# A change to a kernel

A Trainium2 kernel in raw Bass for eight cores. Each change is traced through the code before it is run; then its result is given, and at the end why.

## The inputs

From the reference program:

~~~python
kernel_name = 'mk_seq_preln_d1_jaxref_1024_676e24'
def setup_inputs(seed: int = 0):
    np.random.seed(seed)
    _w = jnp.asarray
    def _L0_attn_setup():
        import jax, jax.numpy as jnp
        import numpy as np
        key = jax.random.key(seed)
        k1, k2, k3 = jax.random.split(key, 3)
        B, S, D, N = (2, 2048, 1024, 16)
        H = D // N
        x = jax.random.normal(k1, (B, S, D), dtype=jnp.float32)
        W_qkv = jax.random.normal(k2, (N, D, 3 * H), dtype=jnp.float32) / np.sqrt(D).astype(np.float32)
        W_out = jax.random.normal(k3, (N, H, D), dtype=jnp.float32) / np.sqrt(D).astype(np.float32)
        return {'x': x, 'W_qkv': W_qkv, 'W_out': W_out}
    _L0_attn_in = _L0_attn_setup()
    def _L0_ffn_setup():
        import jax, jax.numpy as jnp
        import numpy as np
        B, S, D = (4, 2048, 1024)
        N_EXPERTS, EXPERT_SIZE = (16, 256)
        WIDTH = N_EXPERTS * EXPERT_SIZE
        key = jax.random.key(seed)
        k_x, k_w1, k_w2, k_g = jax.random.split(key, 4)
        x = jax.random.normal(k_x, (B, S, D), dtype=jnp.float32)
        w1 = jax.random.normal(k_w1, (D, WIDTH), dtype=jnp.float32) / np.sqrt(D).astype(np.float32)
        b1 = jnp.zeros((WIDTH,), dtype=jnp.float32)
        w2 = jax.random.normal(k_w2, (WIDTH, D), dtype=jnp.float32) / np.sqrt(WIDTH).astype(np.float32)
        b2 = jnp.zeros((D,), dtype=jnp.float32)
        return {'x': x, 'w1': w1, 'b1': b1, 'w2': w2, 'b2': b2}
    _L0_ffn_in = _L0_ffn_setup()
    _d = {
        "L0_attn_x": _L0_attn_in["x"],
        "L0_attn_W_qkv": _L0_attn_in["W_qkv"],
        "L0_attn_W_out": _L0_attn_in["W_out"],
        "L0_ffn_w1": _L0_ffn_in["w1"],
        "L0_ffn_b1": _L0_ffn_in["b1"],
        "L0_ffn_w2": _L0_ffn_in["w2"],
        "L0_ffn_b2": _L0_ffn_in["b2"],
    }
    _x0 = _d["L0_attn_x"]
    _d["L0_attn_x"] = jax.random.normal(jax.random.fold_in(jax.random.key(seed), 1), (8, 2048, 1024), dtype=_x0.dtype)
    del _x0
    return _d
~~~

## The kernel

This version passes the check below. Lines that stand in the diff are not repeated here, as marked.

~~~python
import numpy as np
from contextlib import ExitStack
import concourse.bass as bass
import concourse.mybir as mybir
from concourse.bass_utils import run_bass_kernel_spmd
F32 = mybir.dt.float32
BF16 = mybir.dt.bfloat16
AF = mybir.ActivationFunctionType
ALU = mybir.AluOpType
AP = bass.AP
S = 2048
D = 1024
NH = 16
HD = 64
NPAIR = NH // 2
TC = 16
DC = 8
W1N = 4096
NWW = 32
TF = 512
NG = S // TF
EPS = 1e-5
# ... lines 23 to 60 stand in the diff
    w2_d = nc.dram_tensor("w2", [W1N, D], F32, kind="ExternalInput")
    b2_d = nc.dram_tensor("b2", [1, D], F32, kind="ExternalInput")
    identf_d = nc.dram_tensor("identf", [128, 128], F32, kind="ExternalInput")
    maskd_d = nc.dram_tensor("maskd", [128, 128], F32, kind="ExternalInput")
    y_d = nc.dram_tensor("y", [S, D], F32, kind="ExternalOutput")
    w1b_d = nc.dram_tensor("w1b", [8, 128, DC * 512], BF16, kind="Internal")
    w2b_d = nc.dram_tensor("w2b", [128, NWW * D], BF16, kind="Internal")
    with ExitStack() as ctx:
        def sb(name, shape, dt):
            return ctx.enter_context(nc.sbuf_tensor(name, shape, dt))
        def sem(name):
            return ctx.enter_context(nc.semaphore(name))
        x_sb = sb("x_sb", [128, TC, D], F32)
        lnf_sb = sb("lnf_sb", [128, DC, S], BF16)
        wstage = sb("wstage", [128, 8, 1024], BF16)
        identb = sb("identb_sb", [128, 128], BF16)
        maskd = sb("maskd_sb", [128, 128], BF16)
# ... lines 78 to 100 stand in the diff
        lnf2_sb = sb("lnf2_sb", [128, 2, DC, TF], BF16)
        arena = ctx.enter_context(nc.psum_tensor([128, 8, 512], F32))
        AR = 8 * 512
        def bankap(b, n=512, row0=0, rows=128):
            return AP(arena, row0 * AR + b * 512, [[AR, rows], [1, n]])
        def w2ap(ww, col):
            if ww < 16:
                return AP(lnf_sb, ww * D + col, [[16 * D, 128], [1, 512]])
            return AP(w2hi_sb, (ww - 16) * D + col, [[16 * D, 128], [1, 512]])
        def slotap(s, dims):
            return AP(wstage, s * 1024, [[8 * 1024, 128]] + dims)
        x_in = [sem(f"x_in{i}") for i in range(4)]
# ... lines 113 to 119 stand in the diff
        b2_in, y_out = sem("b2_in"), sem("y_out")
        pe_wb, pe_tp, pe_v, pe_qk = sem("pe_wb"), sem("pe_tp"), sem("pe_v"), sem("pe_qk")
        pe_s, pe_pv = sem("pe_s"), sem("pe_pv")
        pe_f1, pe_f2 = sem("pe_f1"), sem("pe_f2")
        act_sd, act_lnf, act_v = sem("act_sd"), sem("act_lnf"), sem("act_v")
# ... lines 125 to 133 stand in the diff
                    e.wait_ge(x_in[q - 1], 16)
                e.dma_start(
                    AP(x_sb, q * 4 * D, [[TC * D, 128], [D, 4], [1, D]]),
                    AP(x_d, q * 4 * 128 * D, [[D, 128], [128 * D, 4], [1, D]]),
                ).then_inc(x_in[q], 16)
            e.dma_start(b1c_sb[:, :], b1_d.ap()).then_inc(b1_in, 16)
            def w1_load(n):
                e.dma_start(
                    slotap(4 * (n % 2), [[1, DC * 512]]),
                    AP(w1b_d, (n % 8) * 128 * DC * 512, [[DC * 512, 128], [1, DC * 512]]),
                ).then_inc(w1b_in[n % 2], 16)
            e.wait_ge(w1_cast, 16 * 8)
            for n in range(2):
                e.wait_ge(pe_qk, 48 + 16 * n)
                w1_load(n)
# ... lines 149 to 155 stand in the diff
                    AP(w2b_d, i * 8 * D, [[NWW * D, 128], [1, 8 * D]]),
                ).then_inc(w2b_in[i], 16)
            for g in range(NG):
                for n in range(8 * g + 2, min(8 * g + 10, 8 * NG)):
                    e.wait_ge(pe_f1, 4 * (n - 2) + 4)
                    w1_load(n)
                for i in range(8 * g, 8 * g + 8):
                    e.wait_ge(dve_y, i + 1)
                    e.dma_start(
                        AP(y_d, (i // 2) * 128 * D + 512 * (i % 2), [[D, 128], [1, 512]]),
                        x_sb[:, i // 2, 512 * (i % 2):512 * (i % 2) + 512],
                    ).then_inc(y_out, 16)
            e.wait_ge(b1_in, 16)
            for i in range(4):
                e.wait_ge(x_in[i], 16)
                e.wait_ge(w2b_in[i], 16)
            for i in range(2):
                e.wait_ge(w1b_in[i], 16 * 16)
            e.wait_ge(y_out, 16 * 8 * NG)
        def gpsimd(e):
            e.dma_start(identb[:, :], identf_d.ap()).then_inc(cst_in, 16)
            e.dma_start(maskd[:, :], maskd_d.ap()).then_inc(mask_in, 16)
            for k in range(4):
                if k == 0:
                    e.wait_ge(x_in[0], 16)
                e.dma_start(
                    slotap(2 * k, [[1024, 2], [1, 1024]]),
                    AP(wout_d, k * 256 * D, [[D, 128], [128 * D, 2], [1, D]]),
                ).then_inc(wout_in[k], 16)
# ... lines 185 to 215 stand in the diff
                e.tensor_add(x_sb[:, c, :], x_sb[:, c, :], WB_sb[:, :]).then_inc(pool_b2)
            e.wait_ge(cst_in, 16)
            e.wait_ge(mask_in, 16)
            e.wait_ge(w1_cast, 16 * 8)
            e.wait_ge(w2_cast, 16 * 8)
            for i in range(4):
# ... lines 222 to 227 stand in the diff
                for dc in range(DC):
                    mm = e.matmul(
                        AP(arena, bank * 512 + dc * 128, [[AR, 128], [1, 128]]),
                        lntm_sb[:, buf, dc * 128:(dc + 1) * 128], identb[:, :],
                        start=True, stop=True, skip_group_check=True)
# ... lines 233 to 240 stand in the diff
                    e.wait_ge(act_v, c - 1)
                for h in range(2):
                    for dc in range(DC):
                        if c == 0 and h == 0:
                            e.wait_ge(wv_in[dc], 16)
                        mm = e.matmul(
                            bankap(4 + 2 * (c % 2) + h),
                            lnf_sb[:, dc, c * 128:(c + 1) * 128],
                            wstage[:, dc, h * 512:(h + 1) * 512],
# ... lines 250 to 280 stand in the diff
                            AP(arena, (bank + h) * 512 + off, [[AR, 128], [1, 128]]),
# ... lines 282 to 299 stand in the diff
            for kc in range(DC):
                if kc % 2 == 0:
                    e.wait_ge(wout_in[kc // 2], 16)
                for h in range(2):
                    mm = e.matmul(
                        bankap(6 + h), ones_sb[:, 0:128],
                        wstage[:, kc, h * 512:(h + 1) * 512],
                        start=(kc == 0), stop=(kc == DC - 1), skip_group_check=True)
                if kc % 2 == 1:
                    mm.then_inc(pe_wb)
            e.wait_ge(cst_in, 16)
            for c in range(TC):
                e.wait_ge(dve_ln, c + 1)
                if c >= 2:
                    e.wait_ge(act_lnf, c - 1)
                transposes(c % 4, 2 * (c % 2))
                if c >= 2:
                    v_chunk(c - 2)
# ... lines 318 to 346 stand in the diff
                if t >= 2:
                    e.wait_ge(act_lnf, TC + t - 1)
                transposes(t, 4 + 2 * (t % 2))
            for g in range(NG):
                e.wait_ge(act_lnf, TC + 4 * g + 4)
                for ww in range(NWW):
                    n = NWW * g + ww
                    if ww % 4 == 0:
                        e.wait_ge(w1b_in[(n // 4) % 2], 16 * (n // 8 + 1))
                    if n >= 4:
                        e.wait_ge(dve_h1, n - 3)
                    for dc in range(DC):
                        mm = e.matmul(
                            bankap(ww % 4, TF),
                            AP(wstage, 4 * ((n // 4) % 2) * 1024 + dc * 512 + (ww % 4) * 128,
                               [[8 * 1024, 128], [1, 128]]),
                            lnf2_sb[:, g % 2, dc, :],
                            start=(dc == 0), stop=(dc == DC - 1), skip_group_check=True)
                    mm.then_inc(pe_f1)
                    if g + 1 < NG and ww in (16, 18, 20, 22):
                        t = (ww - 16) // 2
                        e.wait_ge(dve_ln, TC + 4 * (g + 1) + t + 1)
                        if t > 0:
                            e.wait_ge(act_lnf, TC + 4 * (g + 1) + t)
                        transposes(t, 4)
                for i in range(8 * g, 8 * g + 8):
                    c2, dh = (i // 2) % 4, i % 2
                    if i >= 2:
                        e.wait_ge(dve_y, i - 1)
                    for ww in range(NWW):
                        if i == 0 and ww % 8 == 0:
                            e.wait_ge(w2b_in[ww // 8], 16)
                        if i == 8 * g and ww >= 28:
                            e.wait_ge(dve_h1, NWW * g + ww + 1)
                        mm = e.matmul(
                            bankap(6 + dh), h1_sb[:, ww, 128 * c2:128 * c2 + 128],
                            w2ap(ww, 512 * dh),
                            start=(ww == 0), stop=(ww == NWW - 1), skip_group_check=True)
                    mm.then_inc(pe_f2)
        def scalar(e):
            def std(k, i0):
                e.wait_ge(dve_st, 4 * k + 4)
                e.activation(
                    AP(rsd_sb, i0 * 2, [[32, 128], [2, 4]]),
                    AP(bag_sb, i0 * 2 + 1, [[32, 128], [2, 4]]),
                    AF.Sqrt, bias=cst_sb[:, 0:1]).then_inc(act_sd)
            def lnf_evict(idx, dst, bank):
                e.wait_ge(pe_tp, idx + 1)
                e.activation(
                    dst, AP(arena, bank * 512, [[AR, 128], [128, 8], [1, 128]]),
                    AF.Identity).then_inc(act_lnf)
# ... lines 398 to 405 stand in the diff
            for c in range(TC):
                if c % 4 == 0 and c < 12:
                    std(c // 4 + 1, c + 4)
                lnf_evict(c, lnf_sb[:, :, c * 128:c * 128 + 128], 2 * (c % 2))
                if c >= 2:
# ... lines 411 to 441 stand in the diff
                    lnf_evict(
                        TC + 4 * g + t, lnf2_sb[:, g % 2, :, t * 128:t * 128 + 128],
                        4 + 2 * (t % 2) if g == 0 else 4)
        def vector(e):
            def stats(src, idx):
                pb = idx % 2
                e.drain()
                e.bn_stats(bst_sb[:, pb, 0:6], x_sb[:, src, 0:512])
                e.bn_stats(bst_sb[:, pb, 6:12], x_sb[:, src, 512:1024])
                e.drain()
                e.bn_aggr(bag_sb[:, idx, :], bst_sb[:, pb, :]).then_inc(dve_st)
            def rstd(k, i0):
                e.drain()
                e.wait_ge(act_sd, k + 1)
                e.reciprocal(
                    AP(rsd_sb, i0 * 2 + 1, [[32, 128], [2, 4]]),
                    AP(rsd_sb, i0 * 2, [[32, 128], [2, 4]])).then_inc(dve_rstd)
            def normalize(k, src, idx, buf, used):
                if used > 0:
                    e.wait_ge(pe_tp, used)
                e.drain()
                e.wait_ge(dve_rstd, k + 1)
                e.tensor_scalar(
                    lntm_sb[:, buf, :], x_sb[:, src, :],
# ... lines 466 to 504 stand in the diff
                    for c in range(4 * q, 4 * q + 4):
                        stats(c, c)
                    rstd(q, 4 * q)
                if q > 0:
                    for c in range(4 * q - 4, 4 * q):
# ... lines 510 to 548 stand in the diff
            for t in range(4):
                normalize(4, t, t, t, TC)
            e.wait_ge(b1_in, 16)
            for g in range(NG):
                i0 = 4 * ((g + 1) % 2)
                for ww in range(NWW):
                    e.wait_ge(pe_f1, NWW * g + ww + 1)
                    e.tensor_scalar(
                        h1_sb[:, ww, :], bankap(ww % 4, TF), b1c_sb[:, ww:ww + 1], 0.0,
                        op0=ALU.add, op1=ALU.max).then_inc(dve_h1)
                    if g + 1 < NG:
                        if ww in (1, 3, 5, 7):
                            t = ww // 2
                            stats(4 * (g + 1) + t, i0 + t)
                        if ww == 9:
                            rstd(5 + g, i0)
                        if ww in (11, 12, 13, 14):
                            t = ww - 11
                            normalize(5 + g, 4 * (g + 1) + t, i0 + t, t, TC + 4 * g + 4)
                for i in range(8 * g, 8 * g + 8):
                    c, dh = i // 2, i % 2
                    e.wait_ge(pe_f2, i + 1)
                    if dh == 0:
                        e.wait_ge(pool_b2, c + 1)
                    e.tensor_add(
                        x_sb[:, c, 512 * dh:512 * dh + 512], bankap(6 + dh),
                        x_sb[:, c, 512 * dh:512 * dh + 512]).then_inc(dve_y)
        with nc.Block() as block:
            block.sync(sync)
            block.gpsimd(gpsimd)
            block.tensor(tensor)
            block.vector(vector)
            block.scalar(scalar)
    return nc
def kernel(L0_attn_x, L0_attn_W_qkv, L0_attn_W_out, L0_ffn_w1, L0_ffn_b1,
# ... lines 584 to 589 stand in the diff
    w2 = np.ascontiguousarray(np.asarray(L0_ffn_w2, dtype=np.float32))
    b2 = np.ascontiguousarray(np.asarray(L0_ffn_b2, dtype=np.float32)).reshape(1, -1)
    identf = np.eye(128, dtype=np.float32)
    maskd = np.triu(np.full((128, 128), NEG, dtype=np.float32), 1)
    nc = build_program()
    in_maps = []
# ... lines 596 to 602 stand in the diff
    out = np.stack([np.asarray(r["y"]) for r in res.results], axis=0)
    return out
~~~

## The check

Each version is built for the chip and then run in the instruction-level simulator with its race detector on. The run must end, and the outputs must be finite and agree with the reference within bounds. A version can fail by a data race, a semaphore race, a deadlock, NaN or inf, wrong values, a read of memory that it has not written, or a refusal by the build. The simulator fills memory that was never written with NaN and refuses most reads of bytes that still belong to an earlier tile.

## Change 1, to the kernel above

~~~diff
--- before.py
+++ after.py
@@ -23,38 +23,21 @@
 NEG = -1e10
 STEPS = [(qb, j) for qb in range(4) for j in range(4 * qb + 4)]
 NST = len(STEPS)
-SCORE_BANK = (2, 6, 0)
-def pair_order(last):
-    front = []
-    si = kk = rc = 0
-    while si < NST:
-        if not last and rc in (11, 20, 29, 38):
-            front.append(("qk", kk, 2))
-            kk += 2
-        else:
-            front.append(("score", si, rc % 3))
-            si += 1
-        rc += 1
-    r = nse = npv = 0
-    while npv < NST:
-        if r < len(front) and nse - npv < 3:
-            yield front[r]
-            nse += front[r][0] == "score"
-            r += 1
-        else:
-            yield ("pv", npv, 0)
-            qb, j = STEPS[npv]
-            if j == 4 * qb + 3:
-                yield ("epilogue", qb, 0)
-            npv += 1
-def step_cols(si):
+NSTEP = NPAIR * NST
+FILL = [8 if j == 0 else 0 if j == 4 * qb + 3 else 1 for qb, j in STEPS]
+def step_cols(n):
+    pair, si = divmod(n, NST)
     qb, j = STEPS[si]
     qlo = max(128 * j, 512 * qb)
-    return qb, j, qlo, 512 * (qb + 1) - qlo, qlo - 512 * qb
+    return pair, qb, j, qlo, 512 * (qb + 1) - qlo, qlo - 512 * qb
+def is_last(n):
+    qb, j = STEPS[n % NST]
+    return j == 4 * qb + 3
 def build_program():
     nc = bass.Bass("TRN2", target_bir_lowering=False)
     x_d = nc.dram_tensor("x", [S, D], F32, kind="ExternalInput")
-    wqkv_d = nc.dram_tensor("wqkv", [NH, D, 3 * HD], F32, kind="ExternalInput")
+    wqk_d = nc.dram_tensor("wqk", [NPAIR, 128, DC * 256], F32, kind="ExternalInput")
+    wv_d = nc.dram_tensor("wv", [128, DC * D], F32, kind="ExternalInput")
     wout_d = nc.dram_tensor("wout", [NH, HD, D], F32, kind="ExternalInput")
     w1_d = nc.dram_tensor("w1", [D, W1N], F32, kind="ExternalInput")
     b1_d = nc.dram_tensor("b1", [128, NWW], F32, kind="ExternalInput")
@@ -78,23 +61,23 @@
         b1c_sb = sb("b1c_sb", [128, NWW], F32)
         ones_sb = sb("ones_sb", [128, 128], BF16)
         WB_sb = sb("WB_sb", [128, D], F32)
-        lntm_sb = sb("lntm_sb", [128, 4, D], BF16)
+        WBp_sb = sb("WBp_sb", [128, NPAIR, HD], F32)
+        with nc.sbuf_tensor("lntm_sb", [128, 4, D], BF16) as lntm_sb:
+            pass
+        osc_sb = sb("osc_sb", [128, 2, 1024], F32)
         bst_sb = sb("bst_sb", [128, 2, 12], F32)
         bag_sb = sb("bag_sb", [128, 16, 2], F32)
         rsd_sb = sb("rsd_sb", [128, 16, 2], F32)
-        cst_sb = sb("cst_sb", [128, 3], F32)
+        cst_sb = sb("cst_sb", [128, 1], F32)
         actx = ExitStack()
         def asb(name, shape, dt):
             return actx.enter_context(nc.sbuf_tensor(name, shape, dt))
-        v_all = asb("v_all", [128, TC, 1024], BF16)
-        vaug_h = asb("vaug_h", [128, 2, TC * 128], BF16)
+        v_all = asb("v_all", [128, TC, NPAIR, 192], BF16)
         qpair = asb("qpair", [128, 2, S], BF16)
         kpair = asb("kpair", [128, 2, S], BF16)
         p_sb = asb("p_sb", [128, 3, 1024], BF16)
-        rec_sb = asb("rec_sb", [64, 1024], F32)
-        oscr_sb = asb("oscr_sb", [128, 1024], F32)
-        onorm_sb = asb("onorm_sb", [64, 2, S], BF16)
-        tmp_sb = asb("tmp_sb", [128, TC, 64], BF16)
+        rec_sb = asb("rec_sb", [128, 512], F32)
+        t_sb = asb("t_sb", [128, TC, 128], BF16)
         actx.close()
         w2hi_sb = sb("w2hi_sb", [128, 16, D], BF16)
         h1_sb = sb("h1_sb", [128, NWW, TF], BF16)
@@ -113,7 +96,7 @@
         cst_in, mask_in, b1_in = sem("cst_in"), sem("mask_in"), sem("b1_in")
         wout_in = [sem(f"wout_in{i}") for i in range(4)]
         wv_in = [sem(f"wv_in{i}") for i in range(8)]
-        wqk_in = [sem(f"wqk_in{i}") for i in range(8)]
+        wqk_in = [sem(f"wqk_in{i}") for i in range(4)]
         w1_cast, w2_cast = sem("w1_cast"), sem("w2_cast")
         w1b_in = [sem(f"w1b_in{i}") for i in range(2)]
         w2b_in = [sem(f"w2b_in{i}") for i in range(4)]
@@ -125,9 +108,9 @@
         act_p, act_rec = sem("act_p"), sem("act_rec")
         dve_init, dve_wb, dve_st = sem("dve_init"), sem("dve_wb"), sem("dve_st")
         dve_rstd, dve_ln, dve_qk = sem("dve_rstd"), sem("dve_ln"), sem("dve_qk")
-        dve_vaug, dve_oc, dve_on = sem("dve_vaug"), sem("dve_oc"), sem("dve_on")
-        dve_perm, dve_h1, dve_y = sem("dve_perm"), sem("dve_h1"), sem("dve_y")
-        pool_b2 = sem("pool_b2")
+        dve_oc, dve_t = sem("dve_oc"), sem("dve_t")
+        dve_h1, dve_y = sem("dve_h1"), sem("dve_y")
+        pool_b2, pool_ones = sem("pool_b2"), sem("pool_ones")
         def sync(e):
             for q in range(4):
                 if q > 0:
@@ -149,7 +132,7 @@
             e.wait_ge(w2_cast, 16 * 8)
             for i in range(4):
                 if i == 2:
-                    e.wait_ge(dve_vaug, 2 * NPAIR)
+                    e.wait_ge(pe_pv, NSTEP)
                 buf = lnf_sb if i < 2 else w2hi_sb
                 e.dma_start(
                     AP(buf, (i % 2) * 8 * D, [[16 * D, 128], [1, 8 * D]]),
@@ -185,31 +168,32 @@
             for dc in range(DC):
                 e.wait_ge(pe_wb, dc // 2 + 1)
                 e.dma_start(
-                    slotap(dc, [[64, NH], [1, HD]]),
-                    AP(wqkv_d, dc * 128 * 192 + 128,
-                       [[192, 128], [D * 192, NH], [1, HD]]),
+                    slotap(dc, [[1, D]]), AP(wv_d, dc * D, [[DC * D, 128], [1, D]])
                 ).then_inc(wv_in[dc], 16)
-            for n in range(NH):
-                if n < 8:
+            e.memset(
+                AP(v_all, 64, [[TC * NPAIR * 192, 128], [192, TC * NPAIR], [1, 64]]), 1.0
+            ).then_inc(pool_ones)
+            e.wait_ge(dve_wb, 1)
+            e.dma_start(WB_sb[:, :], AP(b2_d, 0, [[0, 128], [1, D]])).then_inc(b2_in, 16)
+            for n in range(NPAIR):
+                if n == 0:
                     e.wait_ge(pe_v, TC)
-                else:
-                    e.wait_ge(pe_qk, 4 * (n - 8) + 4)
+                if n >= 4:
+                    e.wait_ge(pe_qk, 8 * (n - 4) + 8)
                 e.dma_start(
-                    slotap(n % 8, [[128, DC], [1, 128]]),
-                    AP(wqkv_d, n * D * 192, [[192, 128], [128 * 192, DC], [1, 128]]),
-                ).then_inc(wqk_in[n % 8], 16)
-                if n >= 8:
-                    k = n - 8
-                    e.dma_start(
-                        AP(w1b_d, k * 128 * DC * 512, [[DC * 512, 128], [512, DC], [1, 512]]),
-                        AP(w1_d, 512 * k, [[W1N, 128], [128 * W1N, DC], [1, 512]]),
-                    ).then_inc(w1_cast, 16)
-                    e.dma_start(
-                        AP(w2b_d, 4 * k * D, [[NWW * D, 128], [D, 4], [1, D]]),
-                        AP(w2_d, 4 * k * 128 * D, [[D, 128], [128 * D, 4], [1, D]]),
-                    ).then_inc(w2_cast, 16)
-            e.wait_ge(dve_perm, 4 * NPAIR)
-            e.dma_start(WB_sb[:, :], AP(b2_d, 0, [[0, 128], [1, D]])).then_inc(b2_in, 16)
+                    slotap(2 * (n % 4), [[1, DC * 256]]),
+                    AP(wqk_d, n * 128 * DC * 256, [[DC * 256, 128], [1, DC * 256]]),
+                ).then_inc(wqk_in[n % 4], 16)
+                if n >= 4:
+                    for k in range(2 * n - 8, 2 * n - 6):
+                        e.dma_start(
+                            AP(w1b_d, k * 128 * DC * 512, [[DC * 512, 128], [512, DC], [1, 512]]),
+                            AP(w1_d, 512 * k, [[W1N, 128], [128 * W1N, DC], [1, 512]]),
+                        ).then_inc(w1_cast, 16)
+                        e.dma_start(
+                            AP(w2b_d, 4 * k * D, [[NWW * D, 128], [D, 4], [1, D]]),
+                            AP(w2_d, 4 * k * 128 * D, [[D, 128], [128 * D, 4], [1, D]]),
+                        ).then_inc(w2_cast, 16)
             e.wait_ge(b2_in, 16)
             for c in range(TC):
                 e.wait_ge(dve_ln, TC + c + 1)
@@ -222,6 +206,7 @@
                 e.wait_ge(wout_in[i], 16)
             for i in range(8):
                 e.wait_ge(wv_in[i], 16)
+            for i in range(4):
                 e.wait_ge(wqk_in[i], 32)
         def tensor(e):
             def transposes(buf, bank):
@@ -233,8 +218,6 @@
                 mm.then_inc(pe_tp)
             def v_chunk(c):
                 e.wait_ge(act_lnf, c + 1)
-                if c == 0:
-                    e.wait_ge(dve_init, 3)
                 if c == 1:
                     e.wait_ge(dve_wb, 1)
                 if c >= 2:
@@ -250,31 +233,34 @@
                             start=(dc == 0), stop=(dc == DC - 1),
                             skip_group_check=True)
                 mm.then_inc(pe_v)
-            def qk_chunk(pair, ch):
-                n, g = 2 * pair + ch // 4, ch % 4
-                if g == 0:
-                    e.wait_ge(wqk_in[n % 8], 16 * (n // 8 + 1))
-                done = 8 * pair + ch
-                if done >= 2:
+            def qk(pair, m):
+                ch, dc = divmod(m, DC)
+                g, isk, done = ch // 2, ch % 2, 8 * pair + ch
+                if m == 0:
+                    e.wait_ge(wqk_in[pair % 4], 16 * (pair // 4 + 1))
+                if dc == 0 and done >= 2:
                     e.wait_ge(dve_qk, done - 1)
-                for dc in range(DC):
-                    mm = e.matmul(
-                        bankap(g % 2), wstage[:, n % 8, dc * 128:(dc + 1) * 128],
-                        lnf_sb[:, dc, g * 512:(g + 1) * 512],
-                        start=(dc == 0), stop=(dc == DC - 1), skip_group_check=True)
-                mm.then_inc(pe_qk)
-            def score(pair, si, bank):
-                _, j, qlo, w, off = step_cols(si)
-                pr = pair % 2
-                diag = qlo == 128 * j
+                mm = e.matmul(
+                    bankap(6 + isk),
+                    AP(wstage, (pair % 4) * 2048 + dc * 256 + isk * 128,
+                       [[8 * 1024, 128], [1, 128]]),
+                    lnf_sb[:, dc, g * 512:(g + 1) * 512],
+                    start=(dc == 0), stop=(dc == DC - 1), skip_group_check=True)
+                if dc == DC - 1:
+                    mm.then_inc(pe_qk)
+            def score(n):
+                pair, qb, j, qlo, w, off = step_cols(n)
+                pr, bank = pair % 2, 2 * (n % 2)
+                if j == 0:
+                    e.wait_ge(dve_qk, 8 * pair + 2 * qb + 2)
                 for h in range(2):
                     mm = e.matmul(
                         AP(arena, (bank + h) * 512 + off, [[AR, 128], [1, w]]),
                         kpair[h * 64:(h + 1) * 64, pr, j * 128:(j + 1) * 128],
                         qpair[h * 64:(h + 1) * 64, pr, qlo:qlo + w],
                         start=True, stop=True, skip_group_check=True)
-                if diag:
-                    if pair == 0 and si == 0:
+                if qlo == 128 * j:
+                    if n == 0:
                         e.wait_ge(mask_in, 16)
                     for h in range(2):
                         mm = e.matmul(
@@ -282,18 +268,13 @@
                             maskd[:, :], identb[:, :],
                             start=False, stop=True, skip_group_check=True)
                 mm.then_inc(pe_s)
-            def pv(pair, si):
-                qb, j, _, w, off = step_cols(si)
-                e.wait_ge(act_p, pair * NST + si + 1)
-                if j == 0:
-                    if 4 * pair + qb > 0:
-                        e.wait_ge(dve_oc, 2 * (4 * pair + qb))
-                    e.wait_ge(dve_vaug, 2 * pair + 2)
+            def pv(n):
+                pair, qb, j, _, w, off = step_cols(n)
                 for h in range(2):
                     mm = e.matmul(
                         AP(arena, (4 + h) * 512 + off, [[AR, 128], [1, w]]),
-                        vaug_h[:, h, j * 128:(j + 1) * 128],
-                        AP(p_sb, (si % 3) * 1024 + h * 512, [[3 * 1024, 128], [1, w]]),
+                        v_all[:, j, pair, 64 * h:64 * h + 128],
+                        AP(p_sb, (n % 3) * 1024 + h * 512, [[3 * 1024, 128], [1, w]]),
                         start=(j == 0), stop=(j == 4 * qb + 3), skip_group_check=True)
                 mm.then_inc(pe_pv)
             e.wait_ge(dve_init, 1)
@@ -318,29 +299,28 @@
             v_chunk(TC - 2)
             v_chunk(TC - 1)
             e.wait_ge(act_lnf, TC)
-            for ch in range(8):
-                qk_chunk(0, ch)
             e.wait_ge(act_v, TC)
-            for pair in range(NPAIR):
-                if pair == 0:
-                    free = [None, None, (dve_qk, 8)]
-                for kind, i, reg in pair_order(pair == NPAIR - 1):
-                    if kind == "score":
-                        if free[reg] is not None:
-                            e.wait_ge(*free[reg])
-                        if i == 0:
-                            e.wait_ge(dve_qk, 8 * pair + 8)
-                        score(pair, i, SCORE_BANK[reg])
-                        free[reg] = (act_p, pair * NST + i + 1)
-                    elif kind == "qk":
-                        if free[reg] is not None:
-                            e.wait_ge(*free[reg])
-                        qk_chunk(pair + 1, i)
-                        qk_chunk(pair + 1, i + 1)
-                        free[reg] = (dve_qk, 8 * pair + 8 + i + 2)
-                    elif kind == "pv":
-                        pv(pair, i)
-            e.wait_ge(act_p, NPAIR * NST)
+            for m in range(64):
+                qk(0, m)
+            score(0)
+            score(1)
+            e.wait_ge(pool_ones, 1)
+            for n in range(NSTEP):
+                pair, qb, j, _, _, _ = step_cols(n)
+                m = sum(FILL[:n % NST])
+                fill = range(m, m + FILL[n % NST]) if pair + 1 < NPAIR else ()
+                e.wait_ge(act_p, n + 1)
+                if n + 2 < NSTEP:
+                    score(n + 2)
+                if j == 0:
+                    for m in fill:
+                        qk(pair + 1, m)
+                    if n > 0:
+                        e.wait_ge(dve_oc, 2 * (4 * pair + qb))
+                pv(n)
+                if j > 0:
+                    for m in fill:
+                        qk(pair + 1, m)
             e.wait_ge(dve_oc, 8 * NPAIR)
             for t in range(4):
                 e.wait_ge(dve_ln, TC + t + 1)
@@ -398,8 +378,10 @@
             def v_evict(c):
                 e.wait_ge(pe_v, c + 1)
                 e.activation(
-                    v_all[:, c, 0:1024],
-                    AP(arena, (4 + 2 * (c % 2)) * 512, [[AR, 128], [1, 1024]]),
+                    AP(v_all, c * NPAIR * 192,
+                       [[TC * NPAIR * 192, 128], [192, NPAIR], [128, 2], [1, HD]]),
+                    AP(arena, (4 + 2 * (c % 2)) * 512,
+                       [[AR, 128], [128, NPAIR], [64, 2], [1, HD]]),
                     AF.Identity).then_inc(act_v)
             e.wait_ge(dve_init, 2)
             std(0, 0)
@@ -411,31 +393,28 @@
                     v_evict(c - 2)
             v_evict(TC - 2)
             v_evict(TC - 1)
-            for pair in range(NPAIR):
-                for kind, i, reg in pair_order(pair == NPAIR - 1):
-                    if kind == "score":
-                        _, _, _, w, off = step_cols(i)
-                        n = pair * NST + i
-                        e.wait_ge(pe_s, n + 1)
-                        if n >= 3:
-                            e.wait_ge(pe_pv, n - 2)
-                        e.activation(
-                            AP(p_sb, (i % 3) * 1024, [[3 * 1024, 128], [512, 2], [1, w]]),
-                            AP(arena, SCORE_BANK[reg] * 512 + off,
-                               [[AR, 128], [512, 2], [1, w]]),
-                            AF.Exp, scale=cst_sb[:, 1:2]).then_inc(act_p)
-                    elif kind == "epilogue":
-                        ep = 4 * pair + i
-                        e.wait_ge(dve_oc, 2 * ep + 2)
-                        if ep >= 1:
-                            e.wait_ge(dve_on, 2 * ep)
-                        e.activation(
-                            rec_sb[0:64, :], AP(oscr_sb, 64 * 1024, [[1024, 64], [1, 1024]]),
-                            AF.Ln)
-                        e.drain()
-                        e.activation(
-                            rec_sb[0:64, :], rec_sb[0:64, :],
-                            AF.Exp, scale=cst_sb[0:64, 2:3]).then_inc(act_rec)
+            def reciprocal(ep):
+                e.wait_ge(dve_oc, 2 * ep + 2)
+                if ep >= 1:
+                    e.wait_ge(dve_t, ep)
+                e.activation(rec_sb[0:64, :], osc_sb[64:128, ep % 2, 0:512], AF.Ln)
+                e.activation(rec_sb[64:128, :], osc_sb[0:64, ep % 2, 512:1024], AF.Ln)
+                e.drain()
+                e.activation(rec_sb[:, :], rec_sb[:, :], AF.Exp, scale=-1.0).then_inc(act_rec)
+            ep = 0
+            for n in range(NSTEP):
+                _, _, _, _, w, off = step_cols(n)
+                e.wait_ge(pe_s, n + 1)
+                if n >= 3:
+                    e.wait_ge(pe_pv, n - 2)
+                e.activation(
+                    AP(p_sb, (n % 3) * 1024, [[3 * 1024, 128], [512, 2], [1, w]]),
+                    AP(arena, 2 * (n % 2) * 512 + off, [[AR, 128], [512, 2], [1, w]]),
+                    AF.Exp, scale=0.125).then_inc(act_p)
+                if n >= 3 and is_last(n - 3):
+                    reciprocal(ep)
+                    ep += 1
+            reciprocal(ep)
             for g in range(NG):
                 std(4 + g, 4 * (g % 2))
                 for t in range(4):
@@ -466,39 +445,51 @@
                     bag_sb[:, idx, 0:1], rsd_sb[:, idx, 1:2],
                     op0=ALU.subtract, op1=ALU.mult).then_inc(dve_ln)
             def qk_evict(pair, ch):
-                hx, g, pr = ch // 4, ch % 4, pair % 2
+                dst = kpair if ch % 2 else qpair
+                g = ch // 2
                 e.wait_ge(pe_qk, 8 * pair + ch + 1)
                 e.tensor_copy(
-                    qpair[hx * 64:(hx + 1) * 64, pr, g * 512:(g + 1) * 512],
-                    bankap(g % 2, 512, 0, 64))
-                e.tensor_copy(
-                    kpair[hx * 64:(hx + 1) * 64, pr, g * 512:(g + 1) * 512],
-                    bankap(g % 2, 512, 64, 64)).then_inc(dve_qk)
-            def permute(pair):
-                for hx in range(2):
-                    n = 2 * pair + hx
-                    for h2 in range(2):
-                        lo, hi = h2 * 64, (h2 + 1) * 64
-                        e.drain()
+                    dst[:, pair % 2, g * 512:(g + 1) * 512], bankap(6 + ch % 2)
+                ).then_inc(dve_qk)
+            def o_copy(n):
+                pair, qb, _, _, _, _ = step_cols(n)
+                ep = 4 * pair + qb
+                e.wait_ge(pe_pv, n + 1)
+                for h in range(2):
+                    e.tensor_copy(
+                        osc_sb[:, ep % 2, h * 512:(h + 1) * 512], bankap(4 + h)
+                    ).then_inc(dve_oc)
+            def o_finish(ep):
+                pair, qb = divmod(ep, 4)
+                e.wait_ge(act_rec, ep + 1)
+                e.tensor_mul(
+                    AP(rec_sb, 0, [[512, 128], [32, 16], [1, 32]]),
+                    AP(rec_sb, 0, [[512, 128], [32, 16], [1, 32]]),
+                    AP(WBp_sb, pair * HD + 16 * qb, [[NPAIR * HD, 128], [1, 16], [0, 32]]))
+                e.drain()
+                for h in range(2):
+                    for par in range(2):
                         e.tensor_mul(
-                            tmp_sb[lo:hi, :, :],
-                            AP(onorm_sb, hx * S + h2, [[2 * S, 64], [2, TC], [32, 64]]),
-                            AP(WB_sb, 64 * n, [[D, 64], [0, TC], [1, 64]]))
-                        e.drain()
-                        e.tensor_add(
-                            x_sb[lo:hi, :, 64 * n:64 * n + 64],
-                            x_sb[lo:hi, :, 64 * n:64 * n + 64],
-                            tmp_sb[lo:hi, :, :]).then_inc(dve_perm)
+                            AP(t_sb, par * 64 * TC * 128 + h * 64 + 16 * qb,
+                               [[TC * 128, 64], [128, TC], [1, 16]]),
+                            AP(osc_sb, h * 64 * 2048 + (ep % 2) * 1024 + h * 512 + par,
+                               [[2048, 64], [2, TC], [32, 16]]),
+                            AP(rec_sb, h * 64 * 512 + par, [[512, 64], [2, TC], [32, 16]]))
+                e.drain()
+                xs = AP(x_sb, 128 * pair + 16 * qb, [[TC * D, 128], [D, TC], [64, 2], [1, 16]])
+                e.tensor_add(
+                    xs, xs,
+                    AP(t_sb, 16 * qb, [[TC * 128, 128], [128, TC], [64, 2], [1, 16]]),
+                ).then_inc(dve_t)
             e.memset(ones_sb[:, :], 1.0).then_inc(dve_init)
-            e.memset(cst_sb[:, 0:1], EPS)
-            e.memset(cst_sb[:, 1:2], 0.125)
-            e.memset(cst_sb[:, 2:3], -1.0).then_inc(dve_init)
-            e.memset(
-                AP(vaug_h, 64, [[2 * TC * 128, 128], [TC * 128, 2], [128, TC], [1, 64]]),
-                1.0).then_inc(dve_init)
+            e.memset(cst_sb[:, 0:1], EPS).then_inc(dve_init)
             e.wait_ge(pe_wb, 4)
             e.tensor_copy(
-                WB_sb[:, :], AP(arena, 6 * 512, [[AR, 128], [1, 1024]])).then_inc(dve_wb)
+                WBp_sb[0:64, :, :], AP(arena, 6 * 512, [[AR, 64], [128, NPAIR], [1, HD]]))
+            e.tensor_copy(
+                WBp_sb[64:128, :, :],
+                AP(arena, 64 * AR + 6 * 512 + 64, [[AR, 64], [128, NPAIR], [1, HD]])
+            ).then_inc(dve_wb)
             for q in range(5):
                 if q < 4:
                     e.wait_ge(x_in[q], 16)
@@ -510,39 +501,19 @@
                         normalize(q - 1, c, c, c % 4, c - 3)
             for ch in range(8):
                 qk_evict(0, ch)
-            for pair in range(NPAIR):
-                if pair == 0:
-                    e.wait_ge(act_v, TC)
-                else:
-                    e.wait_ge(pe_pv, NST * pair)
-                for hx in range(2):
-                    e.drain()
-                    e.tensor_copy(
-                        AP(vaug_h, hx * TC * 128, [[2 * TC * 128, 128], [128, TC], [1, 64]]),
-                        AP(v_all, 64 * (2 * pair + hx), [[TC * 1024, 128], [1024, TC], [1, 64]]),
-                    ).then_inc(dve_vaug)
-                if pair > 0:
-                    permute(pair - 1)
-                for kind, i, reg in pair_order(pair == NPAIR - 1):
-                    if kind == "qk":
-                        qk_evict(pair + 1, i)
-                        qk_evict(pair + 1, i + 1)
-                    elif kind == "epilogue":
-                        ep = 4 * pair + i
-                        e.wait_ge(pe_pv, NST * pair + 2 * (i + 1) * (i + 2))
-                        for h in range(2):
-                            e.drain()
-                            e.tensor_copy(
-                                AP(oscr_sb, h * 512, [[1024, 128], [1, 512]]),
-                                bankap(4 + h)).then_inc(dve_oc)
-                        e.drain()
-                        e.wait_ge(act_rec, ep + 1)
-                        for h in range(2):
-                            e.tensor_mul(
-                                AP(onorm_sb, h * S + i * 512, [[2 * S, 64], [1, 512]]),
-                                AP(oscr_sb, h * 512, [[1024, 64], [1, 512]]),
-                                rec_sb[0:64, h * 512:(h + 1) * 512]).then_inc(dve_on)
-            permute(NPAIR - 1)
+            ep = 0
+            for n in range(NSTEP):
+                pair, si = divmod(n, NST)
+                if n >= 4 and is_last(n - 4):
+                    o_finish(ep)
+                    ep += 1
+                if pair + 1 < NPAIR:
+                    for ch in range(sum(FILL[:si]) // DC, sum(FILL[:si + 1]) // DC):
+                        qk_evict(pair + 1, ch)
+                if is_last(n):
+                    o_copy(n)
+            e.drain()
+            o_finish(ep)
             for t in range(4):
                 stats(t, t)
             rstd(4, 0)
@@ -584,6 +555,12 @@
            L0_ffn_w2, L0_ffn_b2):
     x = np.ascontiguousarray(np.asarray(L0_attn_x, dtype=np.float32))
     wqkv = np.ascontiguousarray(np.asarray(L0_attn_W_qkv, dtype=np.float32))
+    wqk = np.ascontiguousarray(
+        wqkv[:, :, :128].reshape(NPAIR, 2, DC, 128, 2, HD).transpose(0, 3, 2, 4, 1, 5)
+    ).reshape(NPAIR, 128, DC * 256)
+    wv = np.ascontiguousarray(
+        wqkv[:, :, 128:].reshape(NH, DC, 128, HD).transpose(2, 1, 0, 3)
+    ).reshape(128, DC * D)
     wout = np.ascontiguousarray(np.asarray(L0_attn_W_out, dtype=np.float32))
     w1 = np.ascontiguousarray(np.asarray(L0_ffn_w1, dtype=np.float32))
     b1 = np.ascontiguousarray(np.asarray(L0_ffn_b1, dtype=np.float32).reshape(NWW, 128).T)
@@ -596,7 +573,7 @@
     for b in range(8):
         in_maps.append({
             "x": np.ascontiguousarray(x[b]),
-            "wqkv": wqkv, "wout": wout, "w1": w1, "b1": b1,
+            "wqk": wqk, "wv": wv, "wout": wout, "w1": w1, "b1": b1,
             "w2": w2, "b2": b2, "identf": identf, "maskd": maskd,
         })
     res = run_bass_kernel_spmd(nc, in_maps, core_ids=list(range(8)))
~~~

### Trace

1. Hunks in order.
 - Helpers: `pair_order` goes. `NSTEP`, `FILL`, a six-value `step_cols` and `is_last` arrive. Inputs `wqk` and `wv` replace `wqkv`.
 - SBUF: `WBp_sb`, `t_sb` and `osc_sb` (laid over `lntm_sb`) are new, `v_all` becomes 192 wide, `rec_sb` is reshaped, and `vaug_h`, `oscr_sb`, `onorm_sb`, `tmp_sb` go.
 - Semaphores: `wqk_in` x4, `dve_t`, `pool_ones`. `dve_vaug`, `dve_on`, `dve_perm` go.
 - Sync: w2hi loads wait on `pe_pv`. Pool: a memset of ones, an early b2 load, pair loads.
 - PE: qk banks 6/7, scores in banks 0-3, PV in 4/5.
 - ACT: `v_evict`, `reciprocal`, a flat step loop.
 - DVE: `o_copy`, `o_finish`, `WBp_sb` copies.
 - Host: two weight permutations.

2. Space, in bytes per partition. x 65536, lnf 32768, wstage 16384, identb and maskd 512, b1c 128, ones 256, WB 4096, WBp 2048, lntm/osc 8192, bst 96, bag 128, rsd 128, cst 4 (32 if rounded): 130304. The attention set is 49152+8192+8192+6144+2048+4096 = 77824. The later set is 32768+32768+16384 = 81920. The peak is 212224, against about 208 KiB (the usable size in the Trainium skill's SBUF page). It fits, with about 600 to spare.

3. Does `osc_sb` over `lntm_sb` clash? Both are 8192 bytes. The first `o_copy` waits for `pe_pv` 4, and PE issued every LN1 transpose earlier; matmuls complete in program order. At the other end, `normalize(4, ...)` follows `o_finish(31)`, which waited for `act_rec` 32, so ACT's reads of `osc_sb` are over; the drains in `stats` and `normalize` cover DVE's own reads. Clean.

4. Later set over the attention set. w2hi covers the first 32 KiB of `v_all`; its DMA waits for `pe_pv` 320. h1 covers the rest of `v_all`, `qpair` and `kpair`, written after `pe_f1`. lnf2 covers `p_sb`, `rec_sb` and `t_sb`; ACT writes it after `pe_tp` 17, which needs `dve_ln` 17, behind the last `o_finish`. Ordered.

5. Host layouts. The wqk column is `isk*128 + h*64 + d` for row `dc*128+p`, so the output rows are h0 then h1, as `score` slices them. wv is p, dc, head, d, matching `wstage[:, dc, h*512...]`. `v_evict` reads column `pair*128 + par*64` and writes offset 0 or 128 in each 192 block. Ones sit at 64..127. Slice h=0 is [V0, ones] and h=1 is [ones, V1]; sums land in rows 64-127 of bank 4 and rows 0-63 of bank 5, exactly what the two `Ln` calls read. Who writes the ones before PV? Pool's memset, closed by `e.wait_ge(pool_ones, 1)`; ACT writes disjoint bytes, closed by `act_v` 16.

6. wstage. Pair n uses slots 2*(n%4) and the next. n=0 waits for `pe_v` 16, n=4 for `pe_qk` 8, n=7 for 32. w1 load 0 takes slots 0-3 (pairs 4 and 5) after `pe_qk` 48; load 1 takes slots 4-7 (pairs 6 and 7) after 64. Casts k run 0..7, giving 128 on each cast semaphore. Each `wqk_in` sees 16 then 32, the second issued only after PE passed the first. lnf is overwritten after `pe_qk` 64.

7. FILL sums: 10+14+18+22 = 64, all eight chunks. Chunk ch uses bank 6+ch%2 and waits for `dve_qk` done-1, so the chunk two earlier has left the bank. DVE's ranges at si=0, 4 and 38 evict chunks 0, 1 and 7, matching where PE finishes them. `score` at qb needs Q group qb and K groups up to qb, chunks through 2qb+1; the wait is 8*pair+2qb+2. The qpair buffer of pair-1 was last read by a score issued at iteration 40*pair-3, ahead of the qk matmuls whose count DVE awaits.

8. Score banks: `score(n+2)` reuses the banks of step n after `act_p` n+1. p slot n%3 waits for `pe_pv` n-2, so pv(n-3) is complete. Banks 4/5 restart after `dve_oc` 2*ep. FFN1's banks 0-3 are free after `act_p` 320. No collision appears.

9. Could the three engines lock up? Take last step m=39 (ep 3). ACT runs exp(42), then `reciprocal(3)`: it needs `dve_oc` 8 (DVE at 39) and `dve_t` 3 (`o_finish(2)` at DVE step 27). exp(42) needs score 42, issued at PE step 40 before the `dve_oc` wait. DVE at 43 calls `o_finish(3)`, which needs `act_rec` 4 from ACT step 42, and only then `o_copy(43)`. ACT at 46 needs `dve_t` 4 from DVE step 43. At a five-chunk distance such as m=3, PE step 4 fills chunk 1 after scoring step 6, and DVE evicts it at step 4 before `o_finish(0)` at 8. No cycle. Finishes in the loop number 31, plus one after it, on both engines.

10. Epilogue arithmetic. The old code sends O[s=32*dd+2*tc+h2] to partition h2*64+p, chunk tc, column 64*head+dd, times WB. The new product reads `par + 2*tc + 32*dd'` for dd=16*qb+dd', writing partition par*64+p, column h*64+16*qb+dd'. `WBp_sb` rows 0-63 hold even heads (psum column 128*pair) and rows 64-127 odd heads (+64); the zero step spreads each over 32 columns of `rec_sb`. `xs` starts at 128*pair+16*qb with step 64 between heads. It matches.

11. Hazards inside it: each product has its SBUF inputs starting at the same partition (h*64), so the VectorE quadrant hang condition is not met. `e.drain()` separates the rec scaling, the t products and the add. ACT drains between `Ln` and the in-place `Exp`, and its next `Ln` waits for `dve_t` ep. `osc_sb` half ep%2 is rewritten only after `o_finish(ep-2)`.

12. Small ones. The dropped `dve_init` 3 belonged to the removed vaug memset; two increments remain, and ACT waits for 2. `WB_sb` now has the b2 DMA as its only writer, closed by `b2_in`. New patterns have at most three free dims; `scale=0.125` and `scale=-1.0` are immediates, which ACTIVATE takes.

13. Forecast: no fault was found. The riskiest access is `osc_sb` over `lntm_sb` together with the shifted epilogues; `e.wait_ge(pe_pv, n + 1)`, `e.wait_ge(act_rec, ep + 1)` and `e.wait_ge(dve_t, ep)` are among the waits that close it. The remaining doubt is the margin of about 600 bytes and Pool's strided ones beside ACT's writes. A pass is expected.

Verdict before the run: it passes the check (chance of passing: 84 in 100).

### Result

The version passed the check. It also gave the right result on a Trainium2 chip.

## Why change 1 passed

A near version deadlocked:

~~~text
DeadlockException: Deadlock detected!
simulate(): machine quiescent with 5 timeline(s) still parked — deadlock:
  Core 0: PE waits for DVE, DVE waits for PE.
  Core 0: PE is stuck at I-1167 (EventSemaphore, just before kernel.py:257): dve_qk (Sem151) is 15 and must be >= 16. DVE I-5914 (TensorCopy, kernel.py:451) would add 1, but comes 1 instruction after I-5913, where DVE is stuck; 48 more instructions would add to it.
  Core 0: DVE is stuck at I-5913 (EventSemaphore, just before kernel.py:451): pe_qk (Sem136) is 15 and must be >= 16. PE I-1174 (Matmult, kernel.py:243) would add 1, but comes 7 instructions after I-1167, where PE is stuck; 48 more instructions would add to it.
[cut]
~~~

From that version to this one:

~~~diff
--- before.py
+++ after.py
@@ -252,6 +252,6 @@
                 pair, qb, j, qlo, w, off = step_cols(n)
                 pr, bank = pair % 2, 2 * (n % 2)
-                if n % NST == 0:
-                    e.wait_ge(dve_qk, 8 * pair + 8)
+                if j == 0:
+                    e.wait_ge(dve_qk, 8 * pair + 2 * qb + 2)
                 for h in range(2):
                     mm = e.matmul(
~~~

The easiest place to break is the handover between pairs. PE issues `score(n + 2)` at the top of a step, before that step's `qk` fill, so the first score of the next pair comes at si 38 of the current one. `FILL` has placed 63 of the 64 matmuls by then; m = 63, which completes chunk 7, is step 38's own fill, behind the score.

The near version waited there for `8 * pair + 8`. For pair 1 that is `dve_qk` 16, and the message shows exactly this: `dve_qk` is 15, `pe_qk` is 15, and PE I-1174, which would add the missing one, comes 7 instructions after the wait at I-1167. DVE's TensorCopy I-5914 comes just after its own wait for `pe_qk` 16. Each waits for the other.

`e.wait_ge(dve_qk, 8 * pair + 2 * qb + 2)` asks for 10 there. That covers chunks 0 and 1, the q and k groups that qb 0 reads, finished by steps 0 and 4. Later query blocks wait again at `j == 0`; qb 3's full count is asked at si 22 of its own pair, long after fill m = 63 was issued. The rule comes from the code: an in-order engine must not wait for an increment that depends on its own later instruction. The message confirms it.

The trace in hindsight. The forecast was right. Step 7 came nearest: it recounted `FILL` to 64 and matched the `dve_qk` count to the chunks read, which shows that the wait is large enough. Neither it nor step 9 tested whether the wait can be met where PE issues it, before fill m = 63, the one place where the near version locked up.

One false number, in step 9: "before `o_finish(0)` at 8". `is_last(n - 4)` with last step 3 gives n = 7; the order claimed still holds.

The result settles step 13's doubt about the margin of about 600 bytes, since the build accepted it, and the ones beside ACT's writes caused no failure in the simulator or the chip run.

To carry over. When work for the next iteration is spread as filler and a consumer is issued ahead of a step's fill, count the fill already issued at each wait: the awaited value must cover what is read and must not include an increment that depends on fill still behind the wait on the same engine.
